# A change to a kernel

A Trainium2 kernel in Tile. Each change is traced through the code before it is run; then its result is given, and at the end why.

## The reference

~~~python
import numpy as np
import jax
import jax.numpy as jnp
def _softmax(x, axis=-1):
    return jax.nn.softmax(x, axis=axis)
def _gelu(x):
    return jax.nn.gelu(x, approximate=True)
def _silu(x):
    return jax.nn.silu(x)
def _sigmoid(x):
    return jax.nn.sigmoid(x)
def _layernorm(x, axis=-1, eps=1e-05):
    m = jnp.mean(x, axis=axis, keepdims=True)
    v = jnp.var(x, axis=axis, keepdims=True)
    return (x - m) / jnp.sqrt(v + eps)
def _scatter_add(tgt, idx, src, axis=0):
    return tgt.at[idx].add(src)
def _segment_sum(src, seg, n):
    return jax.ops.segment_sum(src, seg, n)
kernel_name = 'mk_flamingo_gated_d1_seqx_r4_d4e787'
def setup_inputs(seed: int=0):
    np.random.seed(seed)
    _w = jnp.asarray
    def _rec_inputs():
        import jax
        import jax.numpy as jnp
        _rk = jax.random.key(seed)
        x = 7.22e-05 + 1 * jax.random.normal(jax.random.fold_in(_rk, 1), (4, 512, 512), jnp.float32)
        _lenS = 512 - jax.random.randint(jax.random.fold_in(_rk, 7), (4,), 0, max(1, 512 // 4) + 1, jnp.int32)
        _lenS2 = 64 - jax.random.randint(jax.random.fold_in(_rk, 8), (4,), 0, max(1, 64 // 4) + 1, jnp.int32)
        _ctx_512P = jax.random.normal(jax.random.fold_in(_rk, 11), (4, 16, 128), jnp.float32)
        _ctx_512c = jax.random.dirichlet(jax.random.fold_in(_rk, 511), 0.3 * jnp.ones((16,), jnp.float32), (4, 64))
        _ctx_512t = jnp.einsum('bsk,bkd->bsd', _ctx_512c, _ctx_512P)
        _ctx_512t = _ctx_512t * jax.lax.rsqrt(jnp.mean(jnp.square(_ctx_512t)) + 1e-12) * 0.953939
        ctx_512 = -0.000514642 + 1.00011 * (_ctx_512t + 0.3 * jax.random.normal(jax.random.fold_in(_rk, 611), (4, 64, 128), jnp.float32))
        _g = jax.random.normal(jax.random.fold_in(_rk, 9001), (2, 1), jnp.float32)
        _g = jnp.sign(_g) * jnp.maximum(jnp.abs(_g), 1.0) + (_g == 0) * 1.0
        g_xattn = _g[0]
        g_ffn = _g[1]
        return (x, ctx_512, g_xattn, g_ffn)
    x, ctx_512, g_xattn, g_ffn = _rec_inputs()
    def _L0_xattn_setup():
        import jax, jax.numpy as jnp
        import numpy as np
        B, S, H, NH, L = (2, 512, 512, 16, 128)
        HD = H // NH
        key = jax.random.key(seed)
        k1, k2, k3, k4, k5 = jax.random.split(key, 5)
        scale = 0.02
        return {'q': jax.random.normal(k1, (B, S, H), dtype=jnp.float32), 'latent_kv': jax.random.normal(k2, (B, S, L), dtype=jnp.float32), 'Wq': jax.random.normal(k3, (H, H), dtype=jnp.float32) * scale, 'Wkv_expand': jax.random.normal(k4, (2 * H, L), dtype=jnp.float32) * scale, 'Wout': jax.random.normal(k5, (H, H), dtype=jnp.float32) * scale}
    _L0_xattn_all = _L0_xattn_setup()
    _L0_xattn_in = {k: v for k, v in _L0_xattn_all.items() if k in ('Wq', 'Wkv_expand', 'Wout')}
    del _L0_xattn_all
    def _L0_ffn_setup():
        import jax, jax.numpy as jnp
        import numpy as np
        B, S, DIM = (2, 512, 512)
        INTER = 256
        E = 8
        K = 2
        N_SHARED = 1
        ROUTE_SCALE = 1.0
        key = jax.random.key(seed)
        ks = jax.random.split(key, 8)
        s_in = 1.0 / np.sqrt(DIM)
        s_hid = 1.0 / np.sqrt(INTER)
        return {'x': jax.random.normal(ks[0], (B, S, DIM), dtype=jnp.float32), 'gate_w': jax.random.normal(ks[1], (E, DIM), dtype=jnp.float32) * s_in, 'w1': jax.random.normal(ks[2], (E, INTER, DIM), dtype=jnp.float32) * s_in, 'w2': jax.random.normal(ks[3], (E, DIM, INTER), dtype=jnp.float32) * s_hid, 'w3': jax.random.normal(ks[4], (E, INTER, DIM), dtype=jnp.float32) * s_in, 'ws1': jax.random.normal(ks[5], (N_SHARED * INTER, DIM), dtype=jnp.float32) * s_in, 'ws2': jax.random.normal(ks[6], (DIM, N_SHARED * INTER), dtype=jnp.float32) * s_hid, 'ws3': jax.random.normal(ks[7], (N_SHARED * INTER, DIM), dtype=jnp.float32) * s_in}
    _L0_ffn_all = _L0_ffn_setup()
    _L0_ffn_in = {k: v for k, v in _L0_ffn_all.items() if k in ('gate_w', 'w1', 'w2', 'w3', 'ws1', 'ws2', 'ws3')}
    del _L0_ffn_all
    return {'x': x, 'ctx_512': ctx_512, 'g_xattn': g_xattn, 'g_ffn': g_ffn, 'L0_xattn_Wq': _L0_xattn_in['Wq'], 'L0_xattn_Wkv_expand': _L0_xattn_in['Wkv_expand'], 'L0_xattn_Wout': _L0_xattn_in['Wout'], 'L0_ffn_gate_w': _L0_ffn_in['gate_w'], 'L0_ffn_w1': _L0_ffn_in['w1'], 'L0_ffn_w2': _L0_ffn_in['w2'], 'L0_ffn_w3': _L0_ffn_in['w3'], 'L0_ffn_ws1': _L0_ffn_in['ws1'], 'L0_ffn_ws2': _L0_ffn_in['ws2'], 'L0_ffn_ws3': _L0_ffn_in['ws3']}
def reference(x, ctx_512, g_xattn, g_ffn, L0_xattn_Wq, L0_xattn_Wkv_expand, L0_xattn_Wout, L0_ffn_gate_w, L0_ffn_w1, L0_ffn_w2, L0_ffn_w3, L0_ffn_ws1, L0_ffn_ws2, L0_ffn_ws3):
    import jax
    import jax.numpy as jnp
    def _L0_xattn_ref(q, latent_kv, Wq, Wkv_expand, Wout):
        import jax, jax.numpy as jnp
        import numpy as np
        B, S, H, NH, L = (2, 512, 512, 16, 128)
        HD = H // NH
        b, sq, _ = q.shape
        sk = latent_kv.shape[1]
        qp = q @ Wq.T
        kv = latent_kv @ Wkv_expand.T
        k, v = jnp.split(kv, 2, axis=-1)
        qh = qp.reshape(b, sq, NH, HD).transpose(0, 2, 1, 3)
        kh = k.reshape(b, sk, NH, HD).transpose(0, 2, 1, 3)
        vh = v.reshape(b, sk, NH, HD).transpose(0, 2, 1, 3)
        inv_sqrt_d = 1.0 / jnp.sqrt(jnp.float32(HD))
        scores = jnp.einsum('bhqd,bhkd->bhqk', qh, kh) * inv_sqrt_d
        causal = jnp.tril(jnp.ones((sq, sk), dtype=bool))
        scores = jnp.where(causal, scores, jnp.finfo(scores.dtype).min)
        attn = jax.nn.softmax(scores, axis=-1)
        out = jnp.einsum('bhqk,bhkd->bhqd', attn, vh)
        out = out.transpose(0, 2, 1, 3).reshape(b, sq, H)
        return out @ Wout.T
    def _L0_ffn_ref(x, gate_w, w1, w2, w3, ws1, ws2, ws3):
        import jax, jax.numpy as jnp
        import numpy as np
        B, S, DIM = (2, 512, 512)
        INTER = 256
        E = 8
        K = 2
        N_SHARED = 1
        ROUTE_SCALE = 1.0
        shape = x.shape
        xf = x.reshape(-1, DIM)
        scores = jax.nn.softmax(xf @ gate_w.T, axis=-1)
        weights, idx = jax.lax.top_k(scores, K)
        weights = weights * ROUTE_SCALE
        h = jnp.einsum('td,eid->eti', xf, w1)
        g = jax.nn.silu(h) * jnp.einsum('td,eid->eti', xf, w3)
        eo = jnp.einsum('eti,edi->etd', g, w2)
        comb = jnp.einsum('tke,tk->te', jax.nn.one_hot(idx, E, dtype=xf.dtype), weights)
        y = jnp.einsum('etd,te->td', eo, comb)
        z = jax.nn.silu(xf @ ws1.T) * (xf @ ws3.T) @ ws2.T
        return (y + z).reshape(shape)
    x = x + jnp.tanh(g_xattn[0]) * _L0_xattn_ref(_layernorm(x, axis=-1), ctx_512, L0_xattn_Wq, L0_xattn_Wkv_expand, L0_xattn_Wout)
    x = x + jnp.tanh(g_ffn[0]) * _L0_ffn_ref(_layernorm(x, axis=-1), L0_ffn_gate_w, L0_ffn_w1, L0_ffn_w2, L0_ffn_w3, L0_ffn_ws1, L0_ffn_ws2, L0_ffn_ws3)
    return x
_drawn_inputs = setup_inputs
def setup_inputs(seed=0):
    import zlib
    import numpy as np
    out = dict(_drawn_inputs(seed))
    spreads = {}
    factors = {'L0_xattn_Wq': 8.0}
    for name, (base, spread) in spreads.items():
        noise = np.random.default_rng([zlib.crc32(name.encode()), seed]).standard_normal(out[name].shape)
        drawn = base * np.exp(spread * noise) if base else spread * noise
        out[name] = jnp.asarray(drawn.astype(out[name].dtype))
    for name, factor in factors.items():
        out[name] = (out[name] * factor).astype(out[name].dtype)
    return out
~~~

## The kernel

This version passes the check below.

~~~python
import math
from contextlib import ExitStack
import concourse.bass as bass
import concourse.tile as tile
from concourse import mybir
from concourse.bass import ts
from concourse.masks import make_identity
from concourse._compat import with_exitstack
F32 = mybir.dt.float32
AF = mybir.ActivationFunctionType
ALU = mybir.AluOpType
AX = mybir.AxisListType
P = 128
B, S, D = 4, 512, 512
SK, L = 64, 128
NH, HD = 16, 32
NE, FF = 8, 256
DC = D // P
QT = S // P
NT = B * QT
FC = FF // P
HC = P // HD
NPAIR = NH // 2
EPS = 1e-5
NEG = -3.0e38
PSUM = bass.MemoryType.PSUM
@with_exitstack
def gated_cross_attention_moe(
    ctx: ExitStack,
    tc: tile.TileContext,
    x: bass.AP,
    ctx_t: bass.AP,
    g_xattn: bass.AP,
    g_ffn: bass.AP,
    wq: bass.AP,
    wkv: bass.AP,
    wo: bass.AP,
    gate_w: bass.AP,
    w13: bass.AP,
    w2: bass.AP,
    out: bass.AP,
):
    nc = tc.nc
    const = ctx.enter_context(tc.tile_pool(name="const", bufs=1))
    small = ctx.enter_context(tc.tile_pool(name="small", bufs=2))
    wpool = ctx.enter_context(tc.tile_pool(name="wpool", bufs=2))
    ps_big = ctx.enter_context(tc.tile_pool(name="ps_big", bufs=2, space=PSUM))
    ps_mm = ctx.enter_context(tc.tile_pool(name="ps_mm", bufs=4, space=PSUM))
    xs = [const.tile([P, QT, D], F32, name=f"x{b}") for b in range(B)]
    x2t = [const.tile([P, DC, S], F32, name=f"x2t{b}") for b in range(B)]
    comb = [const.tile([P, QT, NE], F32, name=f"comb{b}") for b in range(B)]
    rstd1 = [const.tile([P, QT, 1], F32, name=f"rstd1_{b}") for b in range(B)]
    mv1 = [const.tile([P, QT, 2], F32, name=f"mv1_{b}") for b in range(B)]
    gate_sb = const.tile([P, DC, NE], F32, name="gate_sb")
    tg_x = const.tile([P, 1], F32, name="tg_x")
    tg_f = const.tile([P, 1], F32, name="tg_f")
    ident = const.tile([P, P], F32, name="ident")
    make_identity(nc, ident)
    mask = const.tile([P, 1, SK], F32, name="mask")
    nc.gpsimd.memset(mask, 0.0)
    nc.gpsimd.affine_select(
        out=mask[:, 0, :], in_=mask[:, 0, :], compare_op=ALU.is_ge, fill=NEG,
        base=0, pattern=[[-1, SK]], channel_multiplier=1,
    )
    rank_i = const.tile([P, NE], mybir.dt.int32, name="rank_i")
    nc.gpsimd.iota(rank_i, pattern=[[-1, NE]], base=NE, channel_multiplier=0)
    rank = const.tile([P, 1, NE], F32, name="rank")
    nc.vector.tensor_copy(rank[:, 0, :], rank_i)
    def load_expert(e):
        w13_sb = wpool.tile([P, 2, DC, FF], F32, tag="w13", name=f"w13_{e}")
        w2_sb = wpool.tile([P, FC, D], F32, tag="w2", name=f"w2_{e}")
        nc.sync.dma_start(out=w13_sb, in_=w13[e])
        nc.sync.dma_start(out=w2_sb, in_=w2[e])
        return w13_sb, w2_sb
    def layernorm_stats(b, mv, rstd):
        st = small.tile([P, QT, 6], F32, tag="st", name="st")
        for t in range(QT):
            nc.vector.bn_stats(st[:, t, :], xs[b][:, t, :])
            nc.vector.bn_aggr(mv[:, t, :], st[:, t, :])
        ve = small.tile([P, QT, 1], F32, tag="ve", name="ve")
        nc.vector.tensor_scalar(ve, mv[:, :, 1:2], EPS, None, ALU.add)
        sd = small.tile([P, QT, 1], F32, tag="sd", name="sd")
        nc.scalar.activation(sd, ve, AF.Sqrt)
        r = small.tile([P, QT, 1], F32, tag="r", name="r")
        nc.vector.reciprocal(r, sd)
        c = small.tile([P, QT, 1], F32, tag="c", name="c")
        nc.vector.tensor_tensor(c, r, r, ALU.mult)
        nc.vector.tensor_tensor(c, c, ve, ALU.mult)
        nc.vector.tensor_scalar(c, c, -0.5, 1.5, ALU.mult, ALU.add)
        nc.vector.tensor_tensor(rstd, r, c, ALU.mult)
    def normalize_transpose(pool, b, t, mv, rstd, dst):
        xn = pool.tile([P, D], F32, tag="xn", name="xn")
        nc.vector.tensor_scalar(
            xn, xs[b][:, t, :], mv[:, t, 0:1], rstd[:, t, :], ALU.subtract, ALU.mult
        )
        pt = ps_mm.tile([P, DC, P], F32, tag="mm", name="pt")
        for c in range(DC):
            nc.tensor.transpose(pt[:, c, :], xn[:, ts(c, P)], ident)
        nc.scalar.copy(dst[:, :, ts(t, P)], pt)
    with ExitStack() as attn:
        aw = attn.enter_context(tc.tile_pool(name="aw", bufs=1))
        ab = attn.enter_context(tc.tile_pool(name="ab", bufs=1))
        a2 = attn.enter_context(tc.tile_pool(name="a2", bufs=2))
        a3 = attn.enter_context(tc.tile_pool(name="a3", bufs=3))
        wq_sb = aw.tile([P, DC, D], F32, name="wq_sb")
        wkv_sb = aw.tile([L, 2 * D], F32, name="wkv_sb")
        wo_sb = aw.tile([P, DC, D], F32, name="wo_sb")
        ctx_sb = aw.tile([L, B, 2, SK], F32, name="ctx_sb")
        for t in range(QT):
            nc.sync.dma_start(out=xs[0][:, t, :], in_=x[ts(t, P), :])
        nc.sync.dma_start(out=wq_sb, in_=wq)
        for r in range(2):
            nc.scalar.dma_start(out=ctx_sb[:, :, r, :], in_=ctx_t)
        nc.scalar.dma_start(out=wkv_sb, in_=wkv)
        nc.scalar.dma_start(out=tg_x, in_=g_xattn.partition_broadcast(P))
        nc.scalar.dma_start(out=tg_f, in_=g_ffn.partition_broadcast(P))
        for b in range(1, B):
            nc.sync.dma_start(
                out=xs[b], in_=x[ts(b, S), :].rearrange("(t p) d -> p t d", p=P)
            )
        nc.sync.dma_start(out=wo_sb, in_=wo)
        nc.sync.dma_start(out=gate_sb, in_=gate_w)
        weights = {e: load_expert(e) for e in range(2)}
        kbd = [aw.tile([P, DC, HC, SK], F32, name=f"kbd{i}") for i in range(2)]
        vbd = [aw.tile([P, DC, 2, P], F32, name=f"vbd{i}") for i in range(2)]
        for i in range(2):
            nc.gpsimd.memset(kbd[i], 0.0)
            nc.gpsimd.memset(vbd[i], 0.0)
        def project_q(xt, qt, chunks):
            for c in chunks:
                pq = ps_mm.tile([P, S], F32, tag="mm", name="pq")
                for k in range(DC):
                    nc.tensor.matmul(
                        pq, wq_sb[:, k, ts(c, P)], xt[:, k, :],
                        start=(k == 0), stop=(k == DC - 1),
                    )
                nc.scalar.copy(qt[:, c, :], pq)
        def project_kv(b):
            kb, vb = kbd[b % 2], vbd[b % 2]
            pk = ps_mm.tile([P, DC, SK], F32, tag="mm", name="pk")
            for c in range(DC):
                nc.tensor.matmul(
                    pk[:, c, :], wkv_sb[:, ts(c, P)], ctx_sb[:, b, 0, :], start=True, stop=True
                )
            for h in range(HC):
                r = slice(h * HD, (h + 1) * HD)
                nc.vector.tensor_copy(kb[r, :, h, :], pk[r, :, :])
            pv = ps_mm.tile([P, DC, 2, 2, HD], F32, tag="mm", name="pv")
            nc.tensor.matmul(
                pv.rearrange("p c i j d -> p (c i j d)"),
                ctx_sb[:, b, :, :].rearrange("p r k -> p (r k)"),
                wkv_sb[:, D : 2 * D], start=True, stop=True,
            )
            for i in range(2):
                for j in range(2):
                    r = slice(j * SK, (j + 1) * SK)
                    col = (2 * i + j) * HD
                    nc.vector.tensor_copy(vb[r, :, i, col : col + HD], pv[r, :, i, j, :])
        def scores(b, t, qt):
            psc = ps_big.tile([P, NH, SK], F32, tag="big", name="psc")
            for c in range(DC):
                nc.tensor.matmul(
                    psc[:, ts(c, HC), :], qt[:, c, ts(t, P)],
                    kbd[b % 2][:, c, :, :], start=True, stop=True,
                )
            pr = a3.tile([P, NH, SK], F32, tag="pr", name="pr")
            src = psc
            if t == 0:
                nc.vector.tensor_tensor(pr, psc, mask.broadcast_to([P, NH, SK]), ALU.add)
                src = pr
            mx = small.tile([P, NH, 1], F32, tag="mx", name="mx")
            nc.vector.tensor_reduce(mx, src, AX.X, ALU.max)
            nc.vector.tensor_tensor(pr, src, mx.broadcast_to([P, NH, SK]), ALU.subtract)
            nc.scalar.activation(pr, pr, AF.Exp, scale=1.0 / math.sqrt(HD))
            return pr
        def probabilities(pr):
            sm = small.tile([P, NH, 1], F32, tag="sm", name="sm")
            nc.vector.tensor_reduce(sm, pr, AX.X, ALU.add)
            rs = small.tile([P, NH, 1], F32, tag="rs", name="rs")
            nc.vector.reciprocal(rs, sm)
            nc.vector.tensor_tensor(pr, pr, rs.broadcast_to([P, NH, SK]), ALU.mult)
        def transpose_p(pr, prt, t):
            flat = pr.rearrange("p h k -> p (h k)")
            for half in range(2):
                pp = ps_mm.tile([P, NPAIR // 2, P], F32, tag="mm", name="pp")
                for i in range(NPAIR // 2):
                    nc.tensor.transpose(
                        pp[:, i, :], flat[:, ts(half * (NPAIR // 2) + i, P)], ident
                    )
                nc.scalar.copy(prt[:, ts(half, NPAIR // 2), ts(t, P)], pp)
        def attend(b, prt):
            at = ab.tile([P, DC, S], F32, tag="at", name="at")
            for c in range(DC):
                po = ps_mm.tile([P, S], F32, tag="mm", name="po")
                for i in range(2):
                    nc.tensor.matmul(
                        po, vbd[b % 2][:, c, i, :], prt[:, 2 * c + i, :],
                        start=(i == 0), stop=(i == 1),
                    )
                nc.scalar.copy(at[:, c, :], po)
            for t in range(QT):
                pd = ps_mm.tile([P, D], F32, tag="mm", name="pd")
                for c in range(DC):
                    nc.tensor.matmul(
                        pd, at[:, c, ts(t, P)], wo_sb[:, c, :],
                        start=(c == 0), stop=(c == DC - 1),
                    )
                nc.vector.scalar_tensor_tensor(
                    xs[b][:, t, :], pd, tg_x, xs[b][:, t, :], ALU.mult, ALU.add
                )
        def route(b):
            pl = ps_mm.tile([P, QT, NE], F32, tag="mm", name="pl")
            for t in range(QT):
                for k in range(DC):
                    nc.tensor.matmul(
                        pl[:, t, :], x2t[b][:, k, ts(t, P)], gate_sb[:, k, :],
                        start=(k == 0), stop=(k == DC - 1),
                    )
            full = [P, QT, NE]
            def wide(name):
                return small.tile(full, F32, tag=name, name=name)
            def row(src, op, name):
                r = small.tile([P, QT, 1], F32, tag=name, name=name)
                nc.vector.tensor_reduce(r, src, AX.X, op)
                return r
            def first_largest(v, n):
                m = row(v, ALU.max, f"m{n}")
                hit = wide(f"hit{n}")
                nc.vector.tensor_tensor(hit, v, m.broadcast_to(full), ALU.is_equal)
                nc.vector.tensor_tensor(hit, hit, rank.broadcast_to(full), ALU.mult)
                first = row(hit, ALU.max, f"first{n}")
                nc.vector.tensor_tensor(hit, hit, first.broadcast_to(full), ALU.is_equal)
                return m, hit
            lg = wide("lg")
            nc.vector.tensor_copy(lg, pl)
            m1, hot = first_largest(lg, 0)
            rest = wide("rest")
            nc.vector.scalar_tensor_tensor(rest, hot, NEG, lg, ALU.mult, ALU.add)
            _, hot2 = first_largest(rest, 1)
            nc.vector.tensor_tensor(hot, hot, hot2, ALU.add)
            nc.vector.tensor_tensor(lg, lg, m1.broadcast_to(full), ALU.subtract)
            ex = wide("ex")
            nc.scalar.activation(ex, lg, AF.Exp)
            den = row(ex, ALU.add, "den")
            inv = small.tile([P, QT, 1], F32, tag="inv", name="inv")
            nc.vector.reciprocal(inv, den)
            nc.vector.tensor_tensor(ex, ex, inv.broadcast_to(full), ALU.mult)
            nc.vector.scalar_tensor_tensor(comb[b], ex, tg_f, hot, ALU.mult, ALU.mult)
        def new_xt():
            return ab.tile([P, DC, S], F32, tag="xt", name="xt")
        def new_qt():
            return a2.tile([P, DC, S], F32, tag="qt", name="qt")
        def second_norm(b, mv, rstd):
            for t in range(QT):
                normalize_transpose(a3, b, t, mv, rstd, x2t[b])
        layernorm_stats(0, mv1[0], rstd1[0])
        xt = new_xt()
        for t in range(QT):
            normalize_transpose(a3, 0, t, mv1[0], rstd1[0], xt)
        for b in range(1, B):
            layernorm_stats(b, mv1[b], rstd1[b])
        nc.scalar.activation(tg_x, tg_x, AF.Tanh)
        nc.scalar.activation(tg_f, tg_f, AF.Tanh)
        project_kv(0)
        qt = new_qt()
        project_q(xt, qt, range(DC))
        normed = None
        for b in range(B):
            more = b + 1 < B
            prt = ab.tile([P, NPAIR, S], F32, tag="prt", name="prt")
            p0 = scores(b, 0, qt)
            p1 = scores(b, 1, qt)
            if normed:
                second_norm(*normed)
            probabilities(p0)
            if more:
                xt = new_xt()
                for t in range(QT):
                    normalize_transpose(a3, b + 1, t, mv1[b + 1], rstd1[b + 1], xt)
            transpose_p(p0, prt, 0)
            p2 = scores(b, 2, qt)
            probabilities(p1)
            if more:
                qt_next = new_qt()
                project_q(xt, qt_next, range(0, 2))
            transpose_p(p1, prt, 1)
            p3 = scores(b, 3, qt)
            probabilities(p2)
            if more:
                project_q(xt, qt_next, range(2, DC))
            transpose_p(p2, prt, 2)
            probabilities(p3)
            if normed:
                route(normed[0])
            if more:
                project_kv(b + 1)
                qt = qt_next
            transpose_p(p3, prt, 3)
            attend(b, prt)
            mv2 = small.tile([P, QT, 2], F32, tag="mv2", name="mv2")
            rstd2 = small.tile([P, QT, 1], F32, tag="rstd2", name="rstd2")
            layernorm_stats(b, mv2, rstd2)
            normed = (b, mv2, rstd2)
        second_norm(*normed)
        route(normed[0])
    gp = ctx.enter_context(tc.tile_pool(name="gp", bufs=2))
    def hidden(e, b):
        w13_sb = weights[e][0]
        ph = [ps_big.tile([P, FC, S], F32, tag="big", name=f"ph{w}") for w in range(2)]
        for w in range(2):
            for f in range(FC):
                for k in range(DC):
                    nc.tensor.matmul(
                        ph[w][:, f, :], w13_sb[:, w, k, ts(f, P)], x2t[b][:, k, :],
                        start=(k == 0), stop=(k == DC - 1),
                    )
        sl = gp.tile([P, FC, S], F32, tag="sl", name="sl")
        nc.scalar.activation(sl, ph[0], AF.Silu)
        g = gp.tile([P, FC, S], F32, tag="g", name="g")
        nc.vector.tensor_tensor(g, sl, ph[1], ALU.mult)
        return g
    def down(e, b, g):
        w2_sb = weights[e][1]
        for t in range(QT):
            py = ps_mm.tile([P, D], F32, tag="mm", name="py")
            for f in range(FC):
                nc.tensor.matmul(
                    py, g[:, f, ts(t, P)], w2_sb[:, f, :], start=(f == 0), stop=(f == FC - 1)
                )
            scale = tg_f if e == 0 else comb[b][:, t, e - 1 : e]
            nc.vector.scalar_tensor_tensor(
                xs[b][:, t, :], py, scale, xs[b][:, t, :], ALU.mult, ALU.add
            )
            if e == NE:
                nc.sync.dma_start(out=out[ts(b * QT + t, P), :], in_=xs[b][:, t, :])
    pending = None
    for e in range(1 + NE):
        for b in range(B):
            g = hidden(e, b)
            if pending:
                down(*pending)
                if b == 0 and e + 1 <= NE:
                    weights[e + 1] = load_expert(e + 1)
            pending = (e, b, g)
    down(*pending)
def _laid_out(inputs):
    import numpy as np
    a = {name: np.asarray(v) for name, v in inputs.items()}
    def chunked(w):
        w = np.swapaxes(w, -1, -2)
        w = w.reshape(*w.shape[:-2], w.shape[-2] // P, P, w.shape[-1])
        return np.swapaxes(w, -3, -2)
    def experts(shared, routed):
        return chunked(np.concatenate([shared[None], routed], axis=0))
    w1 = experts(a["L0_ffn_ws1"], a["L0_ffn_w1"])
    w3 = experts(a["L0_ffn_ws3"], a["L0_ffn_w3"])
    return {
        "x": a["x"].reshape(B * S, D),
        "ctx_t": a["ctx_512"].transpose(2, 0, 1),
        "g_xattn": a["g_xattn"],
        "g_ffn": a["g_ffn"],
        "wq": chunked(a["L0_xattn_Wq"]),
        "wkv": a["L0_xattn_Wkv_expand"].T,
        "wo": chunked(a["L0_xattn_Wout"]),
        "gate_w": chunked(a["L0_ffn_gate_w"]),
        "w13": np.stack([w1, w3], axis=2),
        "w2": experts(a["L0_ffn_ws2"], a["L0_ffn_w2"]),
    }
def kernel(**inputs):
    import numpy as np
    import concourse.bacc as bacc
    from concourse.bass_utils import run_bass_kernel_spmd
    nc = bacc.Bacc("TRN2", target_bir_lowering=False, num_devices=1)
    arrays, args = {}, []
    for name, a in _laid_out(inputs).items():
        a = np.ascontiguousarray(a)
        arrays[f"in_{name}_dram"] = a
        args.append(
            nc.dram_tensor(
                f"in_{name}_dram", a.shape, mybir.dt.from_np(a.dtype), kind="ExternalInput"
            ).ap()
        )
    args.append(nc.dram_tensor("out_dram", (B * S, D), F32, kind="ExternalOutput").ap())
    with tile.TileContext(nc) as tc:
        gated_cross_attention_moe(tc, *args)
    r = run_bass_kernel_spmd(nc, [arrays], core_ids=[0])
    return r.results[0]["out_dram"].reshape(B, S, D)
~~~

## The check

Each version is built for the chip and then run in the instruction-level simulator with its race detector on. The run must end, and the outputs must be finite and agree with the reference within bounds. A version can fail by a data race, a semaphore race, a deadlock, NaN or inf, wrong values, a read of memory that it has not written, or a refusal by the build. The simulator fills memory that was never written with NaN and refuses most reads of bytes that still belong to an earlier tile. Tile gives a tile its slot at its first write; tiles of one tag take their slots in the order in which the code first writes them, while other ready work may be reordered; a deadlock over slots is found when the kernel is built.

## Change 1, to the kernel above

~~~diff
--- before.py
+++ after.py
@@ -1,12 +1,15 @@
 import math
 from contextlib import ExitStack
+import numpy as np
 import concourse.bass as bass
 import concourse.tile as tile
 from concourse import mybir
-from concourse.bass import ts
+from concourse.bass import IndirectOffsetOnAxis, ds, ts
+from concourse.bass_types import dram_disjoint_views
 from concourse.masks import make_identity
 from concourse._compat import with_exitstack
 F32 = mybir.dt.float32
+I32 = mybir.dt.int32
 AF = mybir.ActivationFunctionType
 ALU = mybir.AluOpType
 AX = mybir.AxisListType
@@ -21,6 +24,10 @@
 FC = FF // P
 HC = P // HD
 NPAIR = NH // 2
+TOPK = 2
+CAP = B * S
+MAXT = (TOPK * B * S + NE * (P - 1)) // P
+ROWS = NE * CAP + (MAXT - TOPK * B * S // P) * P
 EPS = 1e-5
 NEG = -3.0e38
 PSUM = bass.MemoryType.PSUM
@@ -43,35 +50,51 @@
     nc = tc.nc
     const = ctx.enter_context(tc.tile_pool(name="const", bufs=1))
     small = ctx.enter_context(tc.tile_pool(name="small", bufs=2))
-    wpool = ctx.enter_context(tc.tile_pool(name="wpool", bufs=2))
     ps_big = ctx.enter_context(tc.tile_pool(name="ps_big", bufs=2, space=PSUM))
     ps_mm = ctx.enter_context(tc.tile_pool(name="ps_mm", bufs=4, space=PSUM))
+    dram = ctx.enter_context(tc.tile_pool(name="dram", bufs=1, space=bass.MemoryType.DRAM))
     xs = [const.tile([P, QT, D], F32, name=f"x{b}") for b in range(B)]
-    x2t = [const.tile([P, DC, S], F32, name=f"x2t{b}") for b in range(B)]
-    comb = [const.tile([P, QT, NE], F32, name=f"comb{b}") for b in range(B)]
+    gs = [const.tile([P, FC, S], F32, name=f"gs{b}") for b in range(B)]
     rstd1 = [const.tile([P, QT, 1], F32, name=f"rstd1_{b}") for b in range(B)]
     mv1 = [const.tile([P, QT, 2], F32, name=f"mv1_{b}") for b in range(B)]
+    pos = [const.tile([P, B, QT, 1], I32, name=f"pos{k}") for k in range(TOPK)]
+    wt = [const.tile([P, B, QT, 1], F32, name=f"wt{k}") for k in range(TOPK)]
+    taken = [const.tile([P, NE], F32, name=f"taken{b}") for b in range(B + 1)]
     gate_sb = const.tile([P, DC, NE], F32, name="gate_sb")
     tg_x = const.tile([P, 1], F32, name="tg_x")
     tg_f = const.tile([P, 1], F32, name="tg_f")
+    xg_d = dram.tile([ROWS, D], F32, name="xg_d")
+    yg_d = dram.tile([ROWS, D], F32, name="yg_d")
+    xg_w = dram_disjoint_views(xg_d, TOPK * NT)
+    yg_w = dram_disjoint_views(yg_d, MAXT)
     ident = const.tile([P, P], F32, name="ident")
     make_identity(nc, ident)
+    ones = const.tile([P, P], F32, name="ones")
+    nc.gpsimd.memset(ones, 1.0)
+    before = const.tile([P, P], F32, name="before")
+    nc.gpsimd.affine_select(
+        out=before, in_=ones, compare_op=ALU.is_gt, fill=0.0,
+        base=0, pattern=[[1, P]], channel_multiplier=-1,
+    )
+    nc.gpsimd.memset(taken[0], 0.0)
     mask = const.tile([P, 1, SK], F32, name="mask")
     nc.gpsimd.memset(mask, 0.0)
     nc.gpsimd.affine_select(
         out=mask[:, 0, :], in_=mask[:, 0, :], compare_op=ALU.is_ge, fill=NEG,
         base=0, pattern=[[-1, SK]], channel_multiplier=1,
     )
-    rank_i = const.tile([P, NE], mybir.dt.int32, name="rank_i")
-    nc.gpsimd.iota(rank_i, pattern=[[-1, NE]], base=NE, channel_multiplier=0)
-    rank = const.tile([P, 1, NE], F32, name="rank")
-    nc.vector.tensor_copy(rank[:, 0, :], rank_i)
-    def load_expert(e):
-        w13_sb = wpool.tile([P, 2, DC, FF], F32, tag="w13", name=f"w13_{e}")
-        w2_sb = wpool.tile([P, FC, D], F32, tag="w2", name=f"w2_{e}")
-        nc.sync.dma_start(out=w13_sb, in_=w13[e])
-        nc.sync.dma_start(out=w2_sb, in_=w2[e])
-        return w13_sb, w2_sb
+    def counting(name, shape, pattern, base=0):
+        n = int(np.prod(shape))
+        i = const.tile([P, n], I32, name=f"{name}_i")
+        nc.gpsimd.iota(i, pattern=pattern, base=base, channel_multiplier=0)
+        f = const.tile([P, *shape], F32, name=name)
+        flat = f if len(shape) == 1 else f.rearrange("p a b -> p (a b)")
+        nc.vector.tensor_copy(flat, i)
+        return f
+    rank = counting("rank", [1, NE], [[-1, NE]], base=NE)
+    region = counting("region", [1, NE], [[CAP, NE]])
+    tile_start = counting("tile_start", [1, CAP // P], [[P, CAP // P]])
+    tile_no = counting("tile_no", [MAXT, 1], [[1, MAXT]])
     def layernorm_stats(b, mv, rstd):
         st = small.tile([P, QT, 6], F32, tag="st", name="st")
         for t in range(QT):
@@ -88,8 +111,7 @@
         nc.vector.tensor_tensor(c, c, ve, ALU.mult)
         nc.vector.tensor_scalar(c, c, -0.5, 1.5, ALU.mult, ALU.add)
         nc.vector.tensor_tensor(rstd, r, c, ALU.mult)
-    def normalize_transpose(pool, b, t, mv, rstd, dst):
-        xn = pool.tile([P, D], F32, tag="xn", name="xn")
+    def normalize_transpose(xn, b, t, mv, rstd, dst):
         nc.vector.tensor_scalar(
             xn, xs[b][:, t, :], mv[:, t, 0:1], rstd[:, t, :], ALU.subtract, ALU.mult
         )
@@ -97,11 +119,15 @@
         for c in range(DC):
             nc.tensor.transpose(pt[:, c, :], xn[:, ts(c, P)], ident)
         nc.scalar.copy(dst[:, :, ts(t, P)], pt)
+    turned = ctx.enter_context(ExitStack())
+    xp = turned.enter_context(tc.tile_pool(name="xp", bufs=1, side="right"))
+    x2t = [xp.tile([P, DC, S], F32, name=f"x2t{b}") for b in range(B)]
     with ExitStack() as attn:
         aw = attn.enter_context(tc.tile_pool(name="aw", bufs=1))
         ab = attn.enter_context(tc.tile_pool(name="ab", bufs=1))
         a2 = attn.enter_context(tc.tile_pool(name="a2", bufs=2))
         a3 = attn.enter_context(tc.tile_pool(name="a3", bufs=3))
+        a5 = attn.enter_context(tc.tile_pool(name="a5", bufs=5))
         wq_sb = aw.tile([P, DC, D], F32, name="wq_sb")
         wkv_sb = aw.tile([L, 2 * D], F32, name="wkv_sb")
         wo_sb = aw.tile([P, DC, D], F32, name="wo_sb")
@@ -120,7 +146,6 @@
             )
         nc.sync.dma_start(out=wo_sb, in_=wo)
         nc.sync.dma_start(out=gate_sb, in_=gate_w)
-        weights = {e: load_expert(e) for e in range(2)}
         kbd = [aw.tile([P, DC, HC, SK], F32, name=f"kbd{i}") for i in range(2)]
         vbd = [aw.tile([P, DC, 2, P], F32, name=f"vbd{i}") for i in range(2)]
         for i in range(2):
@@ -208,7 +233,7 @@
                 nc.vector.scalar_tensor_tensor(
                     xs[b][:, t, :], pd, tg_x, xs[b][:, t, :], ALU.mult, ALU.add
                 )
-        def route(b):
+        def route(b, xn):
             pl = ps_mm.tile([P, QT, NE], F32, tag="mm", name="pl")
             for t in range(QT):
                 for k in range(DC):
@@ -237,26 +262,61 @@
             rest = wide("rest")
             nc.vector.scalar_tensor_tensor(rest, hot, NEG, lg, ALU.mult, ALU.add)
             _, hot2 = first_largest(rest, 1)
-            nc.vector.tensor_tensor(hot, hot, hot2, ALU.add)
+            both = wide("both")
+            nc.vector.tensor_tensor(both, hot, hot2, ALU.add)
+            earlier = wide("earlier")
+            nc.vector.tensor_copy(earlier[:, 0, :], taken[b])
+            for t in range(QT):
+                nc.vector.tensor_tensor(
+                    earlier[:, t + 1, :] if t + 1 < QT else taken[b + 1],
+                    earlier[:, t, :], both[:, t, :], ALU.add,
+                )
+            pr = ps_mm.tile(full, F32, tag="mm", name="pr")
+            flat = "p t e -> p (t e)"
+            nc.tensor.matmul(
+                pr.rearrange(flat), before, both.rearrange(flat), start=True, stop=False
+            )
+            nc.tensor.matmul(
+                pr.rearrange(flat), ones, earlier.rearrange(flat), start=False, stop=True
+            )
+            place = wide("place")
+            nc.vector.tensor_tensor(place, pr, region.broadcast_to(full), ALU.add)
+            for k, h in enumerate((hot, hot2)):
+                at = wide(f"at{k}")
+                nc.vector.tensor_tensor(at, place, h, ALU.mult)
+                nc.vector.tensor_copy(pos[k][:, b], row(at, ALU.add, f"where{k}"))
+            for t in range(QT):
+                for k in range(TOPK):
+                    nc.gpsimd.indirect_dma_start(
+                        out=xg_w[TOPK * (b * QT + t) + k],
+                        out_offset=IndirectOffsetOnAxis(ap=pos[k][:, b, t, :], axis=0),
+                        in_=xn[t], in_offset=None,
+                    )
             nc.vector.tensor_tensor(lg, lg, m1.broadcast_to(full), ALU.subtract)
             ex = wide("ex")
             nc.scalar.activation(ex, lg, AF.Exp)
             den = row(ex, ALU.add, "den")
             inv = small.tile([P, QT, 1], F32, tag="inv", name="inv")
             nc.vector.reciprocal(inv, den)
-            nc.vector.tensor_tensor(ex, ex, inv.broadcast_to(full), ALU.mult)
-            nc.vector.scalar_tensor_tensor(comb[b], ex, tg_f, hot, ALU.mult, ALU.mult)
+            nc.vector.tensor_scalar(wt[0][:, b], inv, tg_f, None, ALU.mult)
+            nc.vector.tensor_tensor(ex, ex, hot2, ALU.mult)
+            nc.vector.tensor_tensor(wt[1][:, b], row(ex, ALU.add, "second"), wt[0][:, b], ALU.mult)
         def new_xt():
             return ab.tile([P, DC, S], F32, tag="xt", name="xt")
         def new_qt():
             return a2.tile([P, DC, S], F32, tag="qt", name="qt")
+        def first_norm(b, xt):
+            for t in range(QT):
+                xn = a3.tile([P, D], F32, tag="xn", name="xn")
+                normalize_transpose(xn, b, t, mv1[b], rstd1[b], xt)
         def second_norm(b, mv, rstd):
+            xn = [a5.tile([P, D], F32, tag="xn2", name="xn2") for t in range(QT)]
             for t in range(QT):
-                normalize_transpose(a3, b, t, mv, rstd, x2t[b])
+                normalize_transpose(xn[t], b, t, mv, rstd, x2t[b])
+            return xn
         layernorm_stats(0, mv1[0], rstd1[0])
         xt = new_xt()
-        for t in range(QT):
-            normalize_transpose(a3, 0, t, mv1[0], rstd1[0], xt)
+        first_norm(0, xt)
         for b in range(1, B):
             layernorm_stats(b, mv1[b], rstd1[b])
         nc.scalar.activation(tg_x, tg_x, AF.Tanh)
@@ -271,12 +331,11 @@
             p0 = scores(b, 0, qt)
             p1 = scores(b, 1, qt)
             if normed:
-                second_norm(*normed)
+                xn2 = second_norm(*normed)
             probabilities(p0)
             if more:
                 xt = new_xt()
-                for t in range(QT):
-                    normalize_transpose(a3, b + 1, t, mv1[b + 1], rstd1[b + 1], xt)
+                first_norm(b + 1, xt)
             transpose_p(p0, prt, 0)
             p2 = scores(b, 2, qt)
             probabilities(p1)
@@ -291,7 +350,7 @@
             transpose_p(p2, prt, 2)
             probabilities(p3)
             if normed:
-                route(normed[0])
+                route(normed[0], xn2)
             if more:
                 project_kv(b + 1)
                 qt = qt_next
@@ -301,48 +360,149 @@
             rstd2 = small.tile([P, QT, 1], F32, tag="rstd2", name="rstd2")
             layernorm_stats(b, mv2, rstd2)
             normed = (b, mv2, rstd2)
-        second_norm(*normed)
-        route(normed[0])
-    gp = ctx.enter_context(tc.tile_pool(name="gp", bufs=2))
-    def hidden(e, b):
-        w13_sb = weights[e][0]
+        xn2 = second_norm(*normed)
+        route(normed[0], xn2)
+    wres = ctx.enter_context(tc.tile_pool(name="wres", bufs=1, reuse_waits="tile"))
+    gp = ctx.enter_context(tc.tile_pool(name="gp", bufs=2, reuse_waits="tile"))
+    sh13 = wres.tile([P, 2, DC, FF], F32, name="sh13")
+    sh2 = wres.tile([P, FC, D], F32, name="sh2")
+    nc.sync.dma_start(out=sh13, in_=w13[0])
+    nc.sync.dma_start(out=sh2, in_=w2[0])
+    w13_all = wres.tile([P, NE, 2, DC, FF], F32, name="w13_all")
+    w2_all = wres.tile([P, NE, FC, D], F32, name="w2_all")
+    for e in range(NE):
+        nc.sync.dma_start(out=w13_all[:, e], in_=w13[1 + e])
+        nc.sync.dma_start(out=w2_all[:, e], in_=w2[1 + e])
+    pn = ps_mm.tile([P, 1, NE], F32, tag="mm", name="pn")
+    nc.tensor.matmul(pn[:, 0, :], ones, taken[B], start=True, stop=True)
+    n = small.tile([P, NE, 1], F32, tag="n", name="n")
+    nc.vector.tensor_copy(n[:, :, 0], pn[:, 0, :])
+    def table(shape, name):
+        return small.tile([P, *shape], F32, tag=name, name=name)
+    def summed(src, shape, name):
+        r = table(shape, name)
+        nc.vector.tensor_reduce(r, src, AX.X, ALU.add)
+        return r
+    full = [P, NE, CAP // P]
+    starts = table(full[1:], "starts")
+    nc.vector.tensor_tensor(
+        starts, n.broadcast_to(full), tile_start.broadcast_to(full), ALU.is_gt
+    )
+    tiles = table([1, NE], "tiles")
+    nc.vector.tensor_reduce(tiles[:, 0, :], starts, AX.X, ALU.add)
+    ends = table([1, NE], "ends")
+    nc.vector.tensor_copy(ends, tiles)
+    for e in range(1, NE):
+        nc.vector.tensor_tensor(
+            ends[:, :, e : e + 1], ends[:, :, e - 1 : e], tiles[:, :, e : e + 1], ALU.add
+        )
+    full = [P, MAXT, NE]
+    over = table(full[1:], "over")
+    nc.vector.tensor_tensor(
+        over, ends.broadcast_to(full), tile_no.broadcast_to(full), ALU.is_le
+    )
+    expert = summed(over, [MAXT, 1], "expert")
+    nc.vector.tensor_tensor(over, over, tiles.broadcast_to(full), ALU.mult)
+    first = summed(over, [MAXT, 1], "first")
+    rows = table([MAXT, 1], "rows")
+    nc.vector.tensor_tensor(rows, tile_no, first, ALU.subtract)
+    nc.vector.tensor_scalar(rows, rows, float(P), None, ALU.mult)
+    nc.vector.scalar_tensor_tensor(rows, expert, float(CAP), rows, ALU.mult, ALU.add)
+    row_of = const.tile([P, MAXT], I32, name="row_of")
+    nc.vector.tensor_copy(row_of, rows[:, :, 0])
+    nc.vector.tensor_scalar(expert, expert, float(NE - 1), None, ALU.min)
+    expert_of = const.tile([P, MAXT], I32, name="expert_of")
+    nc.vector.tensor_copy(expert_of, expert[:, :, 0])
+    for b in range(B):
         ph = [ps_big.tile([P, FC, S], F32, tag="big", name=f"ph{w}") for w in range(2)]
         for w in range(2):
             for f in range(FC):
                 for k in range(DC):
                     nc.tensor.matmul(
-                        ph[w][:, f, :], w13_sb[:, w, k, ts(f, P)], x2t[b][:, k, :],
+                        ph[w][:, f, :], sh13[:, w, k, ts(f, P)], x2t[b][:, k, :],
                         start=(k == 0), stop=(k == DC - 1),
                     )
-        sl = gp.tile([P, FC, S], F32, tag="sl", name="sl")
-        nc.scalar.activation(sl, ph[0], AF.Silu)
-        g = gp.tile([P, FC, S], F32, tag="g", name="g")
-        nc.vector.tensor_tensor(g, sl, ph[1], ALU.mult)
-        return g
-    def down(e, b, g):
-        w2_sb = weights[e][1]
+        nc.scalar.activation(gs[b], ph[0], AF.Silu)
+        nc.vector.tensor_tensor(gs[b], gs[b], ph[1], ALU.mult)
+    turned.close()
+    mp = ctx.enter_context(tc.tile_pool(name="mp", bufs=3, side="right", reuse_waits="tile"))
+    row_max = ROWS - P
+    def fetch(j):
+        xg = mp.tile([P, D], F32, tag="xg", name="xg")
+        r = nc.sync.value_load(row_of[0:1, j : j + 1], min_val=0, max_val=row_max)
+        nc.sync.dma_start(out=xg, in_=xg_d[ds(r, P), :])
+        return xg, r
+    def turn(xg):
+        pt = ps_mm.tile([P, DC, P], F32, tag="mm", name="pt")
+        for c in range(DC):
+            nc.tensor.transpose(pt[:, c, :], xg[:, ts(c, P)], ident)
+        xgt = mp.tile([P, DC, P], F32, tag="xgt", name="xgt")
+        nc.scalar.copy(xgt, pt)
+        return xgt
+    def hidden(j, xgt):
+        e = nc.tensor.value_load(expert_of[0:1, j : j + 1], min_val=0, max_val=NE - 1)
+        ph = ps_big.tile([P, 2, FF], F32, tag="big", name="ph")
+        for k in range(DC):
+            nc.tensor.matmul(
+                ph, xgt[:, k, :], w13_all[:, ds(e, 1), :, k, :],
+                start=(k == 0), stop=(k == DC - 1),
+            )
+        sl = gp.tile([P, FF], F32, tag="sl", name="sl")
+        nc.scalar.activation(sl, ph[:, 0, :], AF.Silu)
+        g = gp.tile([P, FF], F32, tag="g", name="g")
+        nc.vector.tensor_tensor(g, sl, ph[:, 1, :], ALU.mult)
+        return e, g
+    def turn_g(g):
+        pg = ps_mm.tile([P, FC, P], F32, tag="mm", name="pg")
+        for f in range(FC):
+            nc.tensor.transpose(pg[:, f, :], g[:, ts(f, P)], ident)
+        gt = gp.tile([P, FC, P], F32, tag="gt", name="gt")
+        nc.scalar.copy(gt, pg)
+        return gt
+    def down(j, e, gt, r):
+        py = ps_mm.tile([P, D], F32, tag="mm", name="py")
+        for f in range(FC):
+            nc.tensor.matmul(
+                py, gt[:, f, :], w2_all[:, ds(e, 1), f, :], start=(f == 0), stop=(f == FC - 1)
+            )
+        y = mp.tile([P, D], F32, tag="y", name="y")
+        nc.vector.tensor_copy(y, py)
+        nc.sync.dma_start(out=yg_w[j][ds(r, P), :], in_=y)
+    xg, r = {}, {}
+    for j in range(2):
+        xg[j], r[j] = fetch(j)
+    xgt = {0: turn(xg[0])}
+    last = None
+    for j in range(MAXT):
+        if j + 2 < MAXT:
+            xg[j + 2], r[j + 2] = fetch(j + 2)
+        e, g = hidden(j, xgt.pop(j))
+        if last:
+            down(*last)
+        if j + 1 < MAXT:
+            xgt[j + 1] = turn(xg[j + 1])
+        last = (j, e, turn_g(g), r[j])
+    down(*last)
+    for b in range(B):
         for t in range(QT):
-            py = ps_mm.tile([P, D], F32, tag="mm", name="py")
+            for k in range(TOPK):
+                yk = mp.tile([P, D], F32, tag=f"y{k}", name=f"y{k}")
+                nc.gpsimd.indirect_dma_start(
+                    out=yk, out_offset=None, in_=yg_d,
+                    in_offset=IndirectOffsetOnAxis(ap=pos[k][:, b, t, :], axis=0),
+                )
+                nc.vector.scalar_tensor_tensor(
+                    xs[b][:, t, :], yk, wt[k][:, b, t, :], xs[b][:, t, :], ALU.mult, ALU.add
+                )
+            pz = ps_mm.tile([P, D], F32, tag="mm", name="pz")
             for f in range(FC):
                 nc.tensor.matmul(
-                    py, g[:, f, ts(t, P)], w2_sb[:, f, :], start=(f == 0), stop=(f == FC - 1)
-                )
-            scale = tg_f if e == 0 else comb[b][:, t, e - 1 : e]
+                    pz, gs[b][:, f, ts(t, P)], sh2[:, f, :], start=(f == 0), stop=(f == FC - 1)
+                )
             nc.vector.scalar_tensor_tensor(
-                xs[b][:, t, :], py, scale, xs[b][:, t, :], ALU.mult, ALU.add
-            )
-            if e == NE:
-                nc.sync.dma_start(out=out[ts(b * QT + t, P), :], in_=xs[b][:, t, :])
-    pending = None
-    for e in range(1 + NE):
-        for b in range(B):
-            g = hidden(e, b)
-            if pending:
-                down(*pending)
-                if b == 0 and e + 1 <= NE:
-                    weights[e + 1] = load_expert(e + 1)
-            pending = (e, b, g)
-    down(*pending)
+                xs[b][:, t, :], pz, tg_f, xs[b][:, t, :], ALU.mult, ALU.add
+            )
+            nc.sync.dma_start(out=out[ts(b * QT + t, P), :], in_=xs[b][:, t, :])
 def _laid_out(inputs):
     import numpy as np
     a = {name: np.asarray(v) for name, v in inputs.items()}
~~~

### Trace

1. Hunks in order.
 - Imports and constants: `MAXT`, `ROWS`, `CAP` are new.
 - Pools: `wpool` goes and a DRAM pool arrives with `xg_d` and `yg_d` of [ROWS, D], plus disjoint views. `comb` goes; `gs`, `pos`, `wt`, `taken` are new.
 - Constants: `ones`, `before`, `region`, `tile_start`, `tile_no`.
 - `x2t` moves to a right-side pool, and `a5` holds `xn2`.
 - `route` now ranks tokens and scatters their normalized rows.
 - Tail: resident weights, a tile table, the shared expert's hidden, 39 dynamic tiles, then a gather and the shared down projection.

2. Constants. TOPK*B*S = 4096, and NE*(P-1) = 1016. MAXT = 5112 // 128 = 39. ROWS = 8*2048 + (39-32)*128 = 17280, and `row_max` = 17152. Each token takes two distinct experts, so an expert holds at most 2048 tokens, which equals CAP. Regions cannot overflow.

3. Does the prefix count work? `before` keeps 1 where i - p > 0, so `before.T @ both` counts earlier partitions. `earlier[:, 0, :]` is `taken[b]`; for t = 0, 1, 2 slot t+1 is written, and t = 3 writes `taken[b + 1]`. `ones.T @ earlier` sums over partitions. Both matmuls form one group in one bank, `start=True` then `stop=True`, over the same 32 columns. Values stay below 2^24. `place + region`, masked by one hot expert and summed, gives a unique integer row. `pos` is int32, [P, 1] per scatter. Duplicate indices, about which the Trainium skill's DMA page warns, do not arise: one expert's rows have distinct ranks.

4. Is `hot` still pure when used twice? The old in-place add becomes `both`, so `hot` and `hot2` survive. The top weight is exp(0)/den, so `wt[0] = inv * tg_f`. The second is sum(ex*hot2)*wt[0]. These match the reference's unnormalized top-2 softmax weights.

5. Tile table. `starts` compares n with 0, 128, ..., 1920, so its sum is ceil(n/128). `ends` is a running sum. `over[j,e]` is ends[e] <= j; `expert` counts finished experts and `first` sums their tiles. Row = expert*2048 + (j-first)*128. For j = 0 this is row 0 of the first nonempty expert. For a middle j it is 128-row aligned within its region. With total = 32, j = 38 gives 16384 + 6*128 = 17152, equal to `row_max`. In a dummy tile the expert is 8, clamped to 7 after `rows` was formed. All bounds close.

6. SBUF bytes in the attention phase. `xs` 32768, `gs` 16384, `x2t` 32768. `aw` = 8192+4096+8192+2048+8192+8192 = 38912. `ab` = 32768, `a2` = 16384, `a3` = 18432, `a5` = 10240. The sum is 198656. Other constants come to about 3416: identity, `ones` and `before` 1536, mask 256, gate 128, `tile_no` pair 312, the two index tables 312, and smaller ones. In `small`, the norm and softmax tags hold 400, the route tags 1424 and the tail tags 2324, together 4148, doubled to 8296. The total is 210368, against about 208 KiB. Rounding small tiles to 32 bytes adds about 600. It fits narrowly.

7. SBUF in the tail. `wres` = 8192+4096+65536+32768 = 110592 and `gp` = 6144; with `xs`, `gs`, `x2t` that is again 198656 plus the same small parts. After `turned.close()`, `mp` takes 5 tags * 3 * 2048 = 30720, below the 32768 freed. PSUM remains 2*2 + 4 = 8 banks.

8. Slots. Four `xn2` tiles are live at once against five slots; the next block's second normalization waits on scatters traced earlier. `xg` has three slots, and at `fetch(j+2)` only j+1 still needs its tile, because `turn(j)` came one trip before. `gt`, `sl` and `g` have two slots with one pending trip. `hidden` writes [P, 2, FF], one full bank, before `down(*last)`. No cycle appears.

9. Operands. `w13_all[:, ds(e, 1), :, k, :]` gives 512 moving elements, matching `ph`. GpSimd receives no PSUM operand. Indirect DMAs are issued from GpSimd, as required. Each DVE instruction has at most one PSUM input: `place` uses `pr`, the later add uses `py` or `pz`.

10. DRAM ordering. Scatters use views `2*(b*QT+t)+k`, 0 to 31, with disjoint rows; fetches read `xg_d` itself. Stores use `yg_w[j]`, 39 views, with distinct tile rows even for dummies. Whether the parent read waits for every view is decided in the builder, whose lines are not shown; nothing in the printed lines contradicts it.

11. Who writes every row of `xg_d` that is fetched? The only writers are the scatters: 4096 rows in total. No memset or zero DMA touches `xg_d`. `nc.sync.dma_start(out=xg, in_=xg_d[ds(r, P), :])` always takes 128 rows, and 39 tiles take 4992 rows. So at least 896 rows are read without ever having been written, whatever the counts. For an expert with n = 500, its fourth tile holds 116 written rows and 12 unwritten ones. A dummy tile at row 16384 or above is unwritten throughout.

12. Can all of those rows be harmless? The simulator fills them with NaN. In the matmuls a token is a column of the stationary `xgt`, so NaN stays in that token's output row. Silu, product and down projection also work per token, and the final gather names only real rows. Confinement by row is therefore intended and depends on the transpose.

13. The transpose step: `nc.tensor.transpose(pt[:, c, :], xg[:, ts(c, P)], ident)`. The Trainium skill, in "TensorE: Matmul & The Clock Gate", describes it as a matmul with transpose mode on, `out = in.T @ identity`. Taken as arithmetic, 0 * NaN would spread a padding row over all 128 tokens of a partial tile; as pure movement it stays in one column. The page does not settle this. In either case the fetch into `xg` reads NaN, on every schedule. The old kernel computed all its tiles from written memory and kept its mask finite at -3.0e38.

14. Final loop: `y0`, `y1` gather real rows, both are added to `xs`, then the shared term with `tg_f`. `xs` is the post-attention residual. The algebra is right if padding stays out.

15. Weighing. Counts, space, slots and operands close. What remains certain is that unwritten DRAM rows holding NaN are fetched, from the first partial tile on. The check names reads of unwritten memory and NaN on the way as failures. A pass would need both to be tolerated for confined padding rows and a transpose that only moves data. The forecast is failure through NaN, with an unwritten-read report as the near alternative.

Verdict before the run: it produces NaN or inf (chance of passing: 40 in 100).

### Result

The version produced NaN or inf.

~~~text
NonfiniteError: xg_d_97 has 3584 nan elements, 5.46875%
~~~

## Trying a fix

Step 11 found this fault. The message's 3584 elements are 7 rows of 512, and 5.46875% makes the inspected block 65536 elements, which is one [P, D] fetch from `xg_d`: a partial tile with 7 rows that no scatter wrote. Those rows need finite contents beforehand.

~~~diff
--- before.py
+++ after.py
@@ -147,4 +147,7 @@
         nc.sync.dma_start(out=wo_sb, in_=wo)
         nc.sync.dma_start(out=gate_sb, in_=gate_w)
+        nc.gpsimd.memset(gs[B - 1], 0.0)
+        for i in range(ROWS // P):
+            nc.sync.dma_start(out=xg_d[ts(i, P), :], in_=gs[B - 1][:, 0, :])
         kbd = [aw.tile([P, DC, HC, SK], F32, name=f"kbd{i}") for i in range(2)]
         vbd = [aw.tile([P, DC, 2, P], F32, name=f"vbd{i}") for i in range(2)]
~~~

ROWS // P is exactly 135, so all 17280 rows hold zeros before the scatters, and padding gives finite zeros throughout. `gs[B - 1]` is idle until the tail and costs no new SBUF, where a further 2048-byte tile might not fit. The risk is ordering: the parent writes must precede scatters through `xg_w`, which rests on unprinted builder code. A gather check over all of `yg_d` is a smaller risk. Chance of passing: 77 in 100.

The patched version passed the check.

The run confirms that zeros under the fetched padding rows cure the fault in the simulator. The zero writes have to land before the scatters, whose rows they also cover, and before the fetches; the patched version was not run on a chip. The scatter, the tile table and the dynamic tiles all stay. The price is 135 more DMAs on the sync queue, covering all 17280 rows. Another unused `gs` tile, such as `gs[0]`, could serve as the source. No run isolates how `xg_d` is ordered against its views.

## Why change 1 failed

The rule comes from the check's own text: a version can fail by a read of memory that it has not written, and the simulator fills such memory with NaN. That text makes no exception for a read whose result the outputs ignore. Before the change, expert inputs came from `x2t`, which `normalize_transpose` filled for every token, so no padding rows existed.

On a chip (not run) the padding rows would hold leftover bytes. The final gather names only real rows, so harm depends on whether a NaN or inf pattern there crosses tokens in `nc.tensor.transpose`, which the Trainium skill gives as a product with the identity.

The trace in hindsight. Step 11 decided it, and its count holds: 4992 - 4096 = 896. The SBUF sums of steps 6 and 7 (198656 in both phases) hold too. One detail of step 9 is false: no add reads `py`, which `down` moves out with `nc.vector.tensor_copy(y, py)`; of the pair it names, the final `scalar_tensor_tensor` reads `pz`. Its conclusion, at most one PSUM input per instruction, still holds.

The first result settles the doubt in step 15 about tolerance: confined padding is not accepted. It leaves open step 13's question of how a transpose treats NaN, since the message names the DRAM tile and nothing after it, and the patched version feeds the transpose no NaN. Step 10 rested on builder lines not shown; the patched version passed with the race detector on, which agrees with its reading without showing those lines.

To carry over. When a dense computation becomes a scatter into a buffer padded per group and is read back in fixed blocks, compare rows written with rows read. Any surplus must be left out of the reads or be written before them, even if its results are never used; an initial write that also covers scattered rows must be ordered before the scatters.
